# A change to a kernel

A Trainium2 kernel in raw Bass. Each change is traced through the code before it is run; then its result is given, and at the end why.

## The inputs

From the reference program:

~~~python
kernel_name = 'mk_gnn_ffn_d2_gnn_r16_70a71f'
~~~

The reference program's inputs, by name, type and shape:

~~~text
x: float32 [6250, 256]
src: int32 [100000]
dst: int32 [100000]
edge_attr_64: float32 [100000, 64]
L0_gnn_u: float32 [64, 128]
L0_gnn_W1: float32 [448, 512]
L0_gnn_b1: float32 [512]
L0_gnn_W2: float32 [512, 256]
L0_gnn_b2: float32 [256]
L0_ffn_Wr: float32 [256, 8]
L0_ffn_br: float32 [8]
L0_ffn_W1: float32 [8, 256, 512]
L0_ffn_b1: float32 [8, 512]
L0_ffn_W2: float32 [8, 512, 256]
L0_ffn_b2: float32 [8, 256]
L0_ffn_gamma: float32 [256]
L0_ffn_beta: float32 [256]
L1_gnn_W: float32 [256, 256]
L1_ffn_gate_w: float32 [256, 8]
L1_ffn_gate_b: float32 [8]
L1_ffn_w1: float32 [8, 256, 1024]
L1_ffn_b1: float32 [8, 1024]
L1_ffn_w2: float32 [8, 1024, 256]
L1_ffn_b2: float32 [8, 256]
~~~

## The kernel

This version passes the check below. Parts that the changes do not touch are left out, as marked.

~~~python
import concourse.bass as bass
from concourse import mybir
from contextlib import ExitStack
NODES, EDGES, D, DE, DG = 6250, 100000, 256, 64, 128
P = 125
T, ET = NODES // P, EDGES // P
GT = 2
G, N = T // GT, GT * P
EB = 10
B = ET // EB
K = 5
HID0, HID1, HID2 = 512, 512, 1024
E, CAP = 8, 977
SLOTS = 1000
ST = SLOTS // P
HB = B // 2
CB = (4, 12, 8, 8, 8, 20, 12, 8)
CFIRST = tuple(sum(CB[:c]) for c in range(len(CB)))
CLAST = tuple(CFIRST[c] + CB[c] - 1 for c in range(len(CB)))
GA = 14
BR = 128
TB = -(-NODES // BR)
CG = tuple(-(-((EB * P * n + TB * (BR - 1)) // BR) // GA) for n in CB)
GFIRST = tuple(sum(CG[:c]) for c in range(len(CB)))
NGA = sum(CG)
CW = DE + 1
RW = CW + 2
PB = 7
ND = 5
DB = CFIRST[ND]
CAPS = (2, 3, 2, 2, 2)
RANGES = ((288, (0, 1), 0), (352, (2,), 0), (464, (3,), 0), (304, (4,), 0), (304, (4,), 304))
SPAN = (288, 288, 352, 464, 608)
FIRST_OF = (0, 0, 2, 3, 4)
NK = 48
KD = GA * sum(CG[:ND]) + max(CAPS)
STEP_TILES = tuple(sum(CAPS[c] for c in chunks) for _, chunks, _ in RANGES)
# ... lines 38 to 45 stand in the diff
HB0 = 2 * DB
NHB = 2 * B - HB0
NB = NODES + 128
FIRST_OF_RANGE = tuple(min(r for r in range(len(RANGES)) if c in RANGES[r][1]) for c in range(ND))
MADD = tuple((r, c) for r in range(len(RANGES)) for c in RANGES[r][1])
WP = GA // 2
NV = 4
NS = 4
FAR = 65536.0
ROOT_AT = 20
XH_AT = 30
A2_AT = 42
WEIGHTS_AT = 28
ZHALF = 7
CT = ET // G
ZSEM = (0, 1, 2, 2, 3, 3, 4, 4)
HW = EB // 2
MEAN, RSTD, PROB = range(D, D + 3)
XW = D + 3
EPS = 1e-5
FMAX = 3.4028234663852886e38
class Steps:
    def __init__(self, sem=None):
        self.sem, self.base, self.k = sem, 0, 0
    def up(self):
        self.k += 1
        return 1
    def value(self):
        return self.base + self.k
def in_turns(eng, steps, body, total, head, tail, unit, first=0):
    per = 0
    for g in range(first, first + head):
        had = steps.value()
        body(g)
        per = steps.value() - had
    start = steps.value()
    with eng.Fori((first + head) // unit, (total - tail) // unit) as i:
        for s in range(unit):
            g = i * unit + s
            steps.base, steps.k = start + (g - first - head) * per, 0
            body(g, s)
            assert steps.k == per
    steps.base, steps.k = start + (total - tail - first - head) * per, 0
    for g in range(total - tail, total):
        body(g)
def turns(eng, r, turn):
    turn(r, 0)
    with eng.Fori(1, 3) as i:
        turn(r, i)
    turn(r, 3)
def uses(g, s, each):
    return g * (each // 2) + (each - s * (each // 2))
def build(nc, a, out):
    f32, f32r, bf16, i32, u32 = mybir.dt.float32, mybir.dt.float32r, mybir.dt.bfloat16, mybir.dt.int32, mybir.dt.uint32
    ALU, ACT, AX = mybir.AluOpType, mybir.ActivationFunctionType, mybir.AxisListType.X
    ctx = ExitStack()
    with ctx:
        def sb(name, shape, dt=f32):
            return ctx.enter_context(nc.sbuf_tensor(name, shape, dt))
        def sem(name):
            return ctx.enter_context(nc.semaphore(name))
        place = {}
        def area(name, shape):
            place[name] = -(-nc.sbuf_base // 32) * 32
            return sb(name, shape)
        def dram(name, rows, cols):
            return nc.dram_tensor(name, (rows, cols), f32, kind="Internal").ap()
        sorted_rows = [dram(f"sorted{c}", CG[c] * GA * BR, RW) for c in range(len(CB))]
        node_sum = [dram(f"node_sum{k}", NODES + P, D) for k in range(K)]
        hid_x = nc.dram_tensor("hid_x", (G, 128, 4 * N), f32, kind="Internal").ap()
        h_rows = dram("h_rows", NODES, D)
        h_parts = dram("h_parts", TB * BR, 2 * D)
        ends_kept = dram("ends_kept", P, 3 * ET)
        tab_kept = dram("tab_kept", BR, 2 * ND * TB + ND)
        sorted_ends = nc.dram_tensor("sorted_ends", (BR, 2, KS), f32, kind="Internal").ap()
        x3_rows = dram("x3_rows", NODES, XW)
        x_area = area("x", [128, T * D])
        x = x_area[0:P, :].rearrange("p (t d) -> p t d", t=T)
        big = area("big", [128, T * D])
        mid = area("mid", [128, 10240])
# ... lines 126 to 142 left out
        before = sb("before", [P, P])
# ... lines 144 to 198 left out
        S, o = cut(big, P, o, 2 * EB * P)
# ... lines 200 to 202 left out
        S = S.rearrange("p (s t q) -> p s t q", s=2, t=EB)
# ... lines 204 to 223 left out
        btab = big[:, 11200:11200 + 2 * ND * TB + ND]
        first_words = big[0:1, 11700:11700 + ND * TB].bitcast(i32)
# ... lines 226 to 246 left out
        keep, o = cut(mid, BR, 3200, 2 * GA * NK)
        keep = keep.rearrange("p (c t) -> p c t", c=2)
# ... lines 249 to 286 left out
        for _, c in MADD:
            m_, o = cut(mid, BR, o, TB * CAPS[c])
# ... lines 289 to 302 left out
        tab_in = ends[:, 2800:2800 + 2 * ND * TB + ND]
# ... lines 304 to 336 left out
        dst_in = [a["dst"][CFIRST[c] * EB * P:(CLAST[c] + 1) * EB * P].rearrange("(p i) -> p i", p=P) for c in range(ND)]
# ... lines 338 to 344 left out
        s_raw, s_x, s_wA, s_cst, s_wB, s_b2r = sem("raw_ends_in"), sem("x_in"), sem("wA_in"), sem("small_in"), sem("wB_in"), sem("b2rows_in")
# ... lines 346 to 352 left out
        s_keep, s_kset = sem("sorted_ends_copied"), sem("sorted_ends_placed")
# ... lines 354 to 377 left out
        s_mt = [sem(f"msg_scattered{k}") for k in range(K)]
        s_v3, s_r3, s_x3, s_t3, s_t3e, s_l3, s_l3e = sem("ln3_var"), sem("ln3_rstd"), sem("ln3_rows"), sem("ln3_T_in_psum"), sem("ln3_T_in_sbuf"), sem("gate_in_psum"), sem("gate_in_sbuf")
        s_gate, s_grk = sem("gate_args_probs_onehot_slots"), sem("gate_ranks_then_tokens_in_psum")
        s_rows, s_prob = [sem(f"x3_rows_written{i}") for i in range(2)], sem("probabilities_written")
        s_hot, s_from = sem("slot_onehots_set"), sem("slot_indices_set")
        s_xe, s_wE = [sem(f"slot_rows_in{i}") for i in range(2)], [sem(f"wE_in{i}") for i in range(2)]
        s_t5, s_t5hi, s_t5lo = sem("slots_T_in_psum"), sem("slots_T_hi"), sem("slots_T_lo")
        s_whi, s_wlo, s_h5, s_h5e, s_hhi, s_hlo = sem("wE_hi"), sem("wE_lo"), sem("ffn1_hidden_in_psum"), sem("ffn1_hidden_in_sbuf"), sem("ffn1_hidden_hi"), sem("ffn1_hidden_lo")
        s_o5, s_o5e = sem("ffn1_out_in_psum"), sem("ffn1_out_read")
        s_xn, s_y5, s_base, s_sc = sem("slot_rows_normalised"), sem("results_set"), sem("x3_written"), [sem(f"results_scattered{i}") for i in range(2)]
        s_dsel2, DSEL2 = s_aT, G
        s_adj, ADJ = s_t0, G
        s_adje, ADJE = s_t0e, G
        s_prod, PROD = s_aTe, G
        s_hin, HIN = [s_hxin[0], s_hxin[1], s_hxw], [16 * ((G + 1) // 2), 16 * (G // 2), 16 * G]
        s_radd, RADD = s_x0, G
        s_accT, ACCT = s_cmm, G
        s_upd, UPD = s_h0, 4 * G
        s_hplo, HPLO = s_h1, 2 * G
        s_endk, ENDK = s_raw, 32
        s_tabs, TABS = s_t1, G
        QN = E * ST // GT
        QE = ST // GT
        HALF = (2, 3, 6, 7)
        HALF0 = (2, 3, 6, 1)
        def chunk_of(b):
            return max(c for c in range(len(CB)) if CFIRST[c] <= b)
        def of_expert(e, es, j):
            return (e, es, j) if j < QE else (e + 1, 1 - es, j - QE)
        def weight_piece(k, w1_, w2_):
            return w1_[:, k, :] if k < 2 else w2_[:, 4 * (k - 2):4 * (k - 1), :]
        block = ctx.enter_context(nc.Block())
        @block.sync
        def _(sp):
            steps = Steps()
            def load_ends(c):
                sp.dma_start(src_i[:, CFIRST[c] * EB:(CLAST[c] + 1) * EB], src_in[c]).then_inc(s_src[min(c, 1)], 16)
                if c < ND:
                    sp.dma_start(dst_i[:, CFIRST[c] * EB:(CLAST[c] + 1) * EB], dst_in[c]).then_inc(s_src[min(c, 1)], 16)
            def load_block(b):
                c, k = chunk_of(b), b % NV
                if b >= NV:
                    sp.wait_ge(s_put[k], 16 * EB * (b // NV))
                i = (b - CFIRST[c]) * EB
                sp.dma_start(va[k][:, :, 0:DE], attr[c][:, i:i + EB, :]).then_inc(s_va[k], 16)
            def zero_region(c, j):
                sp.dma_start(sorted_z[c][:, j * GA * RW:(j + 1) * GA * RW], z[:, 0:GA * RW]).then_inc(s_zreg[ZSEM[c]], 16)
            def load_hidden(g, s=None):
                s = g % 2 if s is None else s
                if not (isinstance(g, int) and g < 2):
                    sp.wait_ge(s_h1e, g * 2 - 2)
                sp.dma_start(hx[:, s], hid_x[bass.ds(g, 1)].rearrange("a p (m n) -> p (a m) n", m=4)).then_inc(s_hxin[s], 16)
            load_ends(0)
            load_block(0)
            for c in range(1, len(CB)):
                load_ends(c)
            sp.wait_ge(s_zreg[0], 16 * CG[0])
            for b in range(1, NV):
                load_block(b)
            for j in range(ZHALF):
                zero_region(1, j)
            sp.dma_start(raw_i[:, 0], a["src"].rearrange("(c t p) -> t c p", c=8, p=P)).then_inc(s_raw, 16)
            sp.dma_start(raw_i[:, 1], a["dst"].rearrange("(c t p) -> t c p", c=8, p=P)).then_inc(s_raw, 16)
            sp.dma_start(h_parts[NODES:TB * BR, :], z[0:TB * BR - NODES, 0:2 * D]).then_inc(s_kept, 16)
            regions = [(c, j) for c in range(2, len(CB)) for j in range(CG[c])]
            for b in range(NV, B):
                load_block(b)
                for _ in range(1 + b % 2):
                    if regions:
                        zero_region(*regions.pop(0))
                if b == WEIGHTS_AT:
                    sp.wait_ge(s_rawT, 1)
                    w1 = a["L0_gnn_W1"]
                    sp.dma_start(wA1x, w1[0:D, :].rearrange("(c p) f -> p c f", p=128)).then_inc(s_wA, 16)
                    sp.dma_start(wU, w1[D + DE:D + DE + DG, :]).then_inc(s_wA, 16)
                    sp.dma_start(wA1e, w1[D:D + DE, :]).then_inc(s_wA, 16)
                    sp.dma_start(wA2, a["L0_gnn_W2"].rearrange("(c p) d -> p c d", p=128)).then_inc(s_wA, 16)
            sp.wait_ge(s_hxw, 16 * G)
            load_hidden(0)
            load_hidden(1)
# ... lines 458 to 464 stand in the diff
            sp.wait_ge(s_endk, ENDK + 16)
            sp.wait_ge(s_router, 2)
            for k in range(2):
                e = sp.value_load(rt_id[0:1, k:k + 1], min_val=0, max_val=E - 1)
                sp.dma_start(wB1[:, :, k * HID1:(k + 1) * HID1],
                             a["L0_ffn_W1"][bass.ds(e, 1)].rearrange("a (c p) f -> p (a c) f", p=128)).then_inc(s_wB, 16)
                sp.dma_start(wB2[:, 4 * k:4 * k + 4, :],
                             a["L0_ffn_W2"][bass.ds(e, 1)].rearrange("a (c p) d -> p (a c) d", p=128)).then_inc(s_wB, 16)
                with nc.allow_non_contiguous_dma(reason="a bias as a column"):
                    sp.dma_start(bB1[:, 4 * k:4 * k + 4],
                                 a["L0_ffn_b1"][bass.ds(e, 1)].rearrange("a (c p) -> p (a c)", p=128)).then_inc(s_wB, 16)
                sp.dma_start(b2rows[:, k, :], a["L0_ffn_b2"][bass.ds(e, 1)]).then_inc(s_b2r, 16)
            def store_h(g, s=None):
                if isinstance(g, int) and g == G - 2:
                    sp.wait_ge(s_oB, G)
                    sp.dma_start(ends[0:P, 0:KEPT], ends_kept).then_inc(s_back, 16)
                sp.wait_ge(s_hplo, HPLO + g + 1)
                sp.dma_start(h_v[:, bass.ds(g * GT, GT), :], h_row).then_inc(s_hw[0], 16)
                sp.dma_start(hp_v[:, bass.ds(g * GT, GT), :], h_part_r[:, :, :, :].bitcast(f32).rearrange("p t k d -> p t (k d)")).then_inc(s_hw[1], 16)
            in_turns(sp, steps, store_h, G, 2, 3, 2)
            sp.dma_start(tab_in, tab_kept).then_inc(s_back, 16)
            sp.dma_start(kept_dst, sorted_ends[:, 1, :]).then_inc(s_back, 16)
            sp.dma_start(kept_lo, sorted_ends[:, 0, :]).then_inc(s_back, 16)
            for k in range(2):
                sp.wait_ge(s_hw[k], 16 * G)
            def load_h(r, h, q, i, slot):
                if not (isinstance(i, int) and q + 12 * i < 3):
                    sp.wait_ge(s_prod, PROD + q + 12 * i - 2)
                sp.dma_start(h_in_r[:, slot].bitcast(f32).rearrange("p k d -> p (k d)"), h_parts.rearrange("(b p) d -> b p d", p=BR)[bass.ds(h, 1)].rearrange("a p d -> p (a d)")).then_inc(s_hin[slot], 16)
            def h_turn(r, i):
                for k in range(12):
                    q = r * TB + k + 1
                    load_h(r, i * 12 + k + 1, q, i, q % 3)
            def load_parts():
                for r in range(len(RANGES)):
                    load_h(r, 0, r * TB, 0, r * TB % 3)
                    turns(sp, r, h_turn)
            def load_dst(b, s=None):
                s = b % 2 if s is None else s
                if isinstance(b, int) and b < 2:
                    sp.wait_ge(s_t2, G)
                else:
                    sp.wait_ge(s_dsel, b - 1)
                sp.dma_start(rowb[:, s], a["dst"][bass.ds(b * (EB * P), EB * P)].partition_broadcast(P)
                             .rearrange("p (t q) -> p t q", t=EB)).then_inc(s_drow[s], 16)
            def load_tables(g, s=None):
                s = g % 2 if s is None else s
                if not (isinstance(g, int) and g < 2):
                    sp.wait_ge(s_fs, g - 1)
                for k in range(K):
                    sp.dma_start(tab[:, s, k], ns_v[k][:, bass.ds(g * GT, GT), :]).then_inc(s_drow[s], 16)
            with sp.If_eq(sp.to_reg(sp.value_load(in_order[0:1, 0:1], min_val=0, max_val=1)), 1):
                load_parts()
            with sp.Else():
                sp.wait_ge(s_branch, 1)
                in_turns(sp, steps, load_dst, B, 2, 2, 2)
                for k in range(K):
                    sp.wait_ge(s_mt[k], 16 * EB // K * B)
                in_turns(sp, steps, load_tables, G, 2, 3, 2)
            def store_x3(g, s=None):
                s = g % 2 if s is None else s
                n = bass.ds(g * GT, GT)
                sp.wait_ge(s_upd, UPD + g + 1)
                sp.dma_start(x3_v[:, n, 0:D], x[:, n, :]).then_inc(s_rows[s], 16)
                sp.dma_start(out_v[:, n, :], x[:, n, :]).then_inc(s_base, 16)
            in_turns(sp, steps, store_x3, G, 2, 3, 2)
            sp.wait_ge(s_gate, 2)
            with nc.allow_non_contiguous_dma(reason="three columns of the experts' rows"):
                sp.dma_start(x3_v[:, :, D:XW], row3).then_inc(s_prob, 16)
            def load_expert(e, s=None):
                s = e % 2 if s is None else s
                if isinstance(e, int) and e < 2:
                    if e == 0:
                        sp.wait_ge(s_gate, 4)
                else:
                    sp.wait_ge(s_y5, (e - 1) * QE)
                sp.dma_start(w1E[:, s], a["L1_ffn_w1"][bass.ds(e, 1)].rearrange("a (c p) f -> p (a c) f", p=128)).then_inc(s_wE[s], 16)
                sp.dma_start(w2E[:, s], a["L1_ffn_w2"][bass.ds(e, 1)].rearrange("a (c p) d -> p (a c) d", p=128)).then_inc(s_wE[s], 16)
                with nc.allow_non_contiguous_dma(reason="a bias as a column"):
                    sp.dma_start(b1E[:, s], a["L1_ffn_b1"][bass.ds(e, 1)].rearrange("a (c p) -> p (a c)", p=128)).then_inc(s_wE[s], 16)
# ... lines 545 to 549 left out
        @block.scalar
        def _(act):
            steps = Steps()
            act.wait_ge(s_start, 1)
            act.wait_ge(s_va[0], 16)
            for j in range(CG[0]):
                act.dma_start(sorted_z[0][:, j * GA * RW:(j + 1) * GA * RW], z[:, 0:GA * RW]).then_inc(s_zreg[ZSEM[0]], 16)
            def low_column(b):
                c, k, n = chunk_of(b), b % NV, slice(b * EB, (b + 1) * EB)
                if b == CFIRST[c]:
                    act.wait_ge(s_pos, c + 1)
                if b >= NV:
                    act.wait_ge(s_put[k], 16 * EB * (b // NV))
                act.activation(va[k][:, :, CW:CW + 1], src_lo[:, n].unsqueeze(2), ACT.Copy)
                if b < DB:
                    act.activation(va[k][:, :, CW + 1:RW], dst_p[:, n].unsqueeze(2), ACT.Copy)
                act.activation(to_row[k], pos[:, n], ACT.Copy).then_inc(s_col, 1)
            for b in range(NV):
                low_column(b)
            for j in range(ZHALF, CG[1]):
                act.dma_start(sorted_z[1][:, j * GA * RW:(j + 1) * GA * RW], z[:, 0:GA * RW]).then_inc(s_zreg[ZSEM[1]], 16)
            def row(name):
                return a[name].partition_broadcast(P)
            with nc.allow_non_contiguous_dma(reason="biases and u[0] as columns"):
                act.dma_start(b1A[:, :], a["L0_gnn_b1"].rearrange("(c p) -> p c", p=128)).then_inc(s_cst, 16)
                act.dma_start(u0[:, :], a["L0_gnn_u"][0:1, :].rearrange("a p -> p a")).then_inc(s_cst, 16)
            act.dma_start(b2A[:, :], row("L0_gnn_b2")).then_inc(s_cst, 16)
            act.dma_start(wr[:, :, :], a["L0_ffn_Wr"].rearrange("(c p) e -> p c e", p=128)).then_inc(s_cst, 16)
            act.dma_start(rt[:, 0, :], a["L0_ffn_br"].rearrange("(a e) -> a e", a=1)).then_inc(s_cst, 16)
            act.dma_start(gamma[:, :], row("L0_ffn_gamma")).then_inc(s_cst, 16)
            act.dma_start(beta[:, :], row("L0_ffn_beta")).then_inc(s_cst, 16)
            act.dma_start(wG[:, :, :], a["L1_gnn_W"].rearrange("(c p) e -> p c e", p=128)).then_inc(s_cst, 16)
            act.dma_start(gw[:, :, :], a["L1_ffn_gate_w"].rearrange("(c p) e -> p c e", p=128)).then_inc(s_cst, 16)
            act.dma_start(gb[:, :], row("L1_ffn_gate_b")).then_inc(s_cst, 16)
            for b in range(NV, XH_AT):
                low_column(b)
                j = b - NV
                if j < T // EB:
                    act.dma_start(x[:, j * EB:(j + 1) * EB, :], x_in[:, j * EB:(j + 1) * EB, :]).then_inc(s_x, 16)
            act.wait_ge(s_bA, 1)
            act.wait_ge(s_cst, 160)
            for m in range(4):
                i_ = act.activation(biasA[:, m:m + 1], ps[:, 5, m:m + 1], ACT.Identity, bias=b1A[:, m:m + 1])
            i_.then_inc(s_bAset, 1)
            act.wait_ge(s_bAset, 1)
            blocks = iter(range(XH_AT, B))
            def T0_copy(g, s):
                act.wait_ge(s_t0, g + 1)
                act.activation(xTg[:, s], ps[:, s, 0:2 * N].rearrange("p (c n) -> p c n", c=2), ACT.Copy).then_inc(s_t0e, 1)
            def hidden_x(g, s):
                for m in range(4):
                    act.wait_ge(s_h0, g * 4 + (m + 1))
                    act.activation(hT[:, s, m, :], ps[:, 5 + m % 2, 0:N], ACT.Identity, bias=biasA[:, m:m + 1]).then_inc(s_hx, 1)
                act.wait_ge(s_hx, g * 4 + 4)
                if g > 0:
                    act.wait_ge(s_hxw, g * 16)
                act.dma_start(hid_x[bass.ds(g, 1)].rearrange("a p (m n) -> p (a m) n", m=4), hT[:, s, 0:4, :]).then_inc(s_hxw, 16)
            for g in range(G):
                if g % 8 in (0, 2, 3, 5, 7):
                    low_column(next(blocks))
                T0_copy(g, g % 2)
                if g > 0:
                    hidden_x(g - 1, 1 - g % 2)
            hidden_x(G - 1, (G - 1) % 2)
            def load_sorted(g):
                c = max(c for c in range(len(CB)) if GFIRST[c] <= g)
                j, s = g - GFIRST[c], g % NS
                if j == 0:
                    for k in range(NV):
                        act.wait_ge(s_put[k], 16 * EB * ((CLAST[c] + 1) // NV))
                if g < NS:
                    act.wait_ge(s_cmm, G)
                else:
                    act.wait_ge(s_a2, g - NS + 1)
                act.dma_start(rows2[:, s], sorted_v[c][:, j * GA:(j + 1) * GA, :]).then_inc(s_srow[s], 16)
            def place_kept(c, part):
                r = FIRST_OF_RANGE[c]
                o_ = sum(CAPS[k] for k in RANGES[r][1] if k < c)
                to = kept[:, :, KEPT_AT[r]:KEPT_AT[r] + TB * STEP_TILES[r]].rearrange("p c (h k) -> p c h k", h=TB)
                act.wait_ge(s_keep, sum(CG[:c + 1]) + 1)
# ... lines 630 to 637 stand in the diff
                for c in range(ND):
                    if 0 <= b - KEEP_AT[c] < len(KEEP_PARTS):
                        place_kept(c, b - KEEP_AT[c])
                for _ in range(2 + b % 2):
                    if b >= A2_AT and groups[0] < sum(CG[c] for c in range(len(CB)) if CLAST[c] + NV <= b):
                        load_sorted(groups.pop(0))
            for g in groups:
                load_sorted(g)
            act.wait_ge(s_hxw, 16 * G)
            def aT_copy(g, s):
                act.wait_ge(s_aT, g + 1)
                act.activation(aT[:, s], ps[0:DE, 6, s * N:(s + 1) * N], ACT.Copy).then_inc(s_aTe, 1)
            def hidden(g, s):
                if not (isinstance(g, int) and g < 2):
                    act.wait_ge(s_o0, g - 1)
                for j in range(2):
                    act.wait_ge(s_hadd, g * 2 + (j + 1))
                    act.activation(hT[:, s, 2 * j:2 * j + 2, :], hx[:, s, 2 * j:2 * j + 2, :], ACT.Relu).then_inc(s_h1e, 1)
            def T1_copy(g, s):
                act.wait_ge(s_t1, g + 1)
                for c in range(2):
                    i_ = act.activation(xnT[:, c, bass.ds(g * N, N)], ps[:, 7, c * N:(c + 1) * N], ACT.Copy,
                                        accum_out=msum[:, c, bass.ds(g, 1)])
                i_.then_inc(s_t1e, 1)
            def mlp(g, s=None):
                fixed = isinstance(g, int)
                s = g % 2 if s is None else s
                if not (fixed and g == G - 1):
                    hidden(g + 1, 1 - s)
                if not (fixed and g >= G - 2):
                    aT_copy(g + 2, s)
                if not (fixed and g == 0):
                    T1_copy(g - 1, 1 - s)
            aT_copy(0, 0)
            aT_copy(1, 1)
            hidden(0, 0)
            act.wait_ge(s_kept, 48)
            in_turns(act, steps, mlp, G, 2, 3, 2)
            T1_copy(G - 1, (G - 1) % 2)
            act.wait_ge(s_e1, 1)
            act.activation(rt[:, 2, :], rt[:, 1, :], ACT.Exp, accum_out=rt[:, 9, 0:1]).then_inc(s_e1x, 1)
            act.wait_ge(s_e1, 2)
            act.activation(rt[:, 5, :], rt[:, 4, :], ACT.Exp, accum_out=rt[:, 9, 2:3]).then_inc(s_e1x, 1)
            act.wait_ge(s_e1, 3)
            act.activation(rt[:, 11, 0:2], rt[:, 10, 0:2], ACT.Exp, accum_out=rt[:, 9, 4:5]).then_inc(s_e1x, 1)
            act.wait_ge(s_wbc, 1)
            act.wait_ge(s_wB, 96)
            def x_hi(g, s):
                if not (isinstance(g, int) and g < 2):
                    act.wait_ge(s_hB, g * 4 - 4)
                act.activation(xB_hi[:, s], xnT[:, :, bass.ds(g * N, N)], ACT.Copy).then_inc(s_xhi, 1)
            def T2_copy(g, s):
                act.wait_ge(s_t2, g + 1)
                act.activation(xTg[:, s], ps[:, 0, 0:2 * N].rearrange("p (c n) -> p c n", c=2), ACT.Copy).then_inc(s_t2e, 1)
            def h_copy(g, s):
                act.wait_ge(s_hm, g + 1)
                if not (isinstance(g, int) and g == 0):
                    for k in range(2):
                        act.wait_ge(s_hw[k], g * 16)
                for t in range(GT):
                    act.activation(h_row[:, t], ps[0:P, 7, t * D:(t + 1) * D], ACT.Copy, scale=dis[:, bass.ds(g * GT + t, 1)])
                    i_ = act.activation(h_part_r[:, t, 0], ps[0:P, 7, t * D:(t + 1) * D], ACT.Copy, scale=dis[:, bass.ds(g * GT + t, 1)])
                i_.then_inc(s_hrow, 1)
            def hidden0(g, s):
                def hi(i):
                    act.wait_ge(s_hBe, g * 4 + (i + 1))
                    act.activation(h_hi[:, s, 2 * i:2 * i + 2, :], h0_whole[:, s, 2 * i:2 * i + 2, :], ACT.Copy).then_inc(s_hBhi, 1)
                if not (isinstance(g, int) and g < 2):
                    act.wait_ge(s_oB, g - 1)
                for i in range(4):
                    act.wait_ge(s_hB, g * 4 + (i + 1))
                    for m in (2 * i, 2 * i + 1):
                        i_ = act.activation(h0_whole[:, s, m, :], ps[:, HALF0[i], m % 2 * N:(m % 2 + 1) * N], ACT.Gelu, bias=bB1[:, m:m + 1])
                    i_.then_inc(s_hBe, 1)
                    if i:
                        hi(i - 1)
                hi(3)
            def ffn0(g, s=None):
                fixed = isinstance(g, int)
                s = g % 2 if s is None else s
# ... lines 718 to 725 left out
            for k in range(2):
                h = slice(k * HID1, (k + 1) * HID1)
                act.activation(wB1_hi[:, :, h], wB1[:, :, h], ACT.Copy).then_inc(s_wBhi, 1)
            x_hi(0, 0)
            for k in range(2):
                h = slice(4 * k, 4 * k + 4)
                act.activation(wB2_hi[:, h, :], wB2[:, h, :], ACT.Copy, scale=wcol[:, k:k + 1]).then_inc(s_wBhi, 1)
# ... lines 733 to 739 left out
            def sources(hb, slot, gathers):
                if not (isinstance(hb, int) and hb < 4):
                    act.wait_ge(s_gk[slot], gathers * (16 * HW))
                act.activation(idx4[:, slot, :], src_f[:, bass.ds((HB0 + hb) * HW, HW)], ACT.Copy).then_inc(s_idx, 1)
# ... lines 744 to 751 left out
            def adjacency_copy(r, q, i):
# ... lines 753 to 756 left out
                act.activation(adj[:, s, 0:w], ps[:, 2 + s, 0:w], ACT.Copy).then_inc(s_adje, 1)
# ... lines 758 to 774 left out
            def msg_copy(b, s=None):
# ... lines 776 to 780 left out
                act.activation(ms[:, s].rearrange("p (h t) d -> p h (t d)", h=5), ps[0:P, 0:5, :], ACT.Copy).then_inc(s_mcp, 1)
# ... lines 782 to 793 left out
            def gate_copy(g, s=None):
                s = g % 2 if s is None else s
                act.wait_ge(s_t3, g + 1)
                act.activation(xTg[:, s], ps[:, s, 0:2 * N].rearrange("p (c n) -> p c n", c=2), ACT.Copy).then_inc(s_t3e, 1)
# ... lines 798 to 800 left out
            def split_weights(e, es, k):
                act.activation(weight_piece(k, w1_hi[es], w2_hi[es]), weight_piece(k, w1E[:, es], w2E[:, es]), ACT.Copy).then_inc(s_whi, 1)
            def T5_hi(q, s):
                act.wait_ge(s_t5, q + 1)
                act.activation(xT_hi[:, s], ps[:, s, 0:2 * N].rearrange("p (c n) -> p c n", c=2), ACT.Copy).then_inc(s_t5hi, 1)
            def hidden5(q, s, es):
                fixed = isinstance(q, int)
                def hi(i):
                    act.wait_ge(s_h5e, q * 4 + (i + 1))
                    act.activation(h_hi[:, s, 2 * i:2 * i + 2, :], h_whole[:, 2 * i:2 * i + 2, :], ACT.Copy).then_inc(s_hhi, 1)
# ... lines 811 to 846 left out
        def _(pool):
# ... lines 848 to 871 left out
            def put_rows(b, k, c):
                pool.wait_ge(s_va[k], b * 4 + (16 - 4 * k))
                pool.wait_ge(s_col, b + 1)
                pool.nop(nofuse=True)
                for i in range(EB):
                    nc.gpsimd.indirect_dma_start(sorted_rows[c], bass.IndirectOffsetOnAxis(to_row[k][:, i:i + 1], 0), va[k][:, i, :], None).then_inc(s_put[k], 16)
            def put_blocks(c, first, last):
                with pool.Fori(first // NV, last // NV) as i:
# ... lines 880 to 930 left out
            def gather_in_order(hb, s=None):
# ... lines 932 to 935 left out
                pool.nop(nofuse=True)
                for i in range(HW):
                    nc.gpsimd.indirect_dma_start(mg4[:, s, i, :], None, h_rows, bass.IndirectOffsetOnAxis(idx4[:, s, i:i + 1], 0)).then_inc(s_gk[s], 16)
            def gather(b, s):
# ... lines 940 to 942 left out
                pool.nop(nofuse=True)
                for i in range(EB):
                    nc.gpsimd.indirect_dma_start(mg[:, s, i, :], None, h_rows, bass.IndirectOffsetOnAxis(idx_a[:, s, i:i + 1], 0)).then_inc(s_gk[2 * s + i // HW], 16)
            def messages(b, s=None):
# ... lines 947 to 950 left out
                for i in range(EB):
# ... lines 952 to 954 left out
                    pool.nop(nofuse=True)
# ... lines 956 to 974 left out
            def scatter_results(q, es, j):
                pool.wait_ge(s_y5, q + 1)
                pool.nop(nofuse=True)
# ... lines 978 to 983 left out
            def expert(e, es=None):
                fixed = isinstance(e, int)
                es = e % 2 if es is None else es
                for j in range(QE):
# ... lines 988 to 992 left out
                    if not (fixed and e == E - 1):
                        if j == 0:
                            pool.wait_ge(s_from, e + 2)
                            pool.nop(nofuse=True)
# ... lines 997 to 1001 left out
            pool.nop(nofuse=True)
            for j in range(QE):
                if j >= 2:
                    pool.wait_ge(s_xe[j % 2], 16 * GT)
                    pool.nop(nofuse=True)
# ... lines 1007 to 1012 left out
        def _(dve):
# ... lines 1014 to 1018 left out
            def settle_fixed():
                settle()
                dve.nop(nofuse=True)
# ... lines 1022 to 1037 left out
            def positions(c):
# ... lines 1039 to 1044 left out
                dve.wait_ge(s_src[min(c, 1)], 16 * (len(CB) + ND - 2) if c else 32)
                if c < ND:
# ... lines 1047 to 1100 left out
                if c < ND:
                    v.tensor_copy(btab[:, c * TB:(c + 1) * TB], ps[:, 4, 64:64 + TB]).then_inc(s_dve, st.up())
                    v.tensor_scalar(btab[:, (ND + c) * TB:(ND + c + 1) * TB], ps[:, 4, 128:128 + TB], float(GFIRST[c] * GA), None, ALU.add).then_inc(s_dve, st.up())
# ... lines 1104 to 1124 left out
            def x_stats(b, s=None):
                tiles = b * 5
                dve.nop(nofuse=True)
# ... lines 1128 to 1147 left out
            for c in range(ND):
# ... lines 1149 to 1152 left out
            v.tensor_scalar(bk_ge[0:1, 0:ND * TB], btab[0:1, 0:ND * TB], float(min(CAPS)), None, ALU.is_gt).then_inc(s_dve, st.up())
            settle()
            v.tensor_scalar(bk_ge[0:1, TB:2 * TB], btab[0:1, TB:2 * TB], float(CAPS[1]), None, ALU.is_gt).then_inc(s_dve, st.up())
            settle()
            v.tensor_reduce(bk_ge[0:1, 250:251], bk_ge[0:1, 0:ND * TB], AX, ALU.add).then_inc(s_dve, st.up())
            dve.wait_ge(s_schp, 1)
            for c in range(ND):
                v.tensor_copy(btab[:, 2 * ND * TB + c:2 * ND * TB + c + 1], ps[:, 3, 2 * CFIRST[c]:2 * CFIRST[c] + 1]).then_inc(s_dve, st.up())
# ... lines 1161 to 1165 left out
            for first, last, span in [(CFIRST[c], CLAST[c] + 1, SPAN[c]) for c in range(ND)] + [(DB, B, WN)]:
                n = slice(first * EB, last * EB)
# ... lines 1168 to 1197 left out
            def sorted_hot(g, s=None, kept=True):
# ... lines 1199 to 1202 left out
                if kept:
                    v.tensor_copy(keep[:, :, bass.ds(g * GA, GA)], rows2[:, s, :, CW:RW].rearrange("p t c -> p c t")).then_inc(s_keep, 1)
# ... lines 1205 to 1209 left out
            in_turns(dve, Steps(), sorted_hot_late, NGA, 0, NGA % NS, NS, first=NK)
# ... lines 1211 to 1240 left out
            def ln_stats(rows, s, stat_, mv_, var_, ready, meanwhile=None):
                dve.nop(nofuse=True)
# ... lines 1243 to 1391 left out
            def add_range(r):
                w = RANGES[r][0]
                word = dve.value_load(range_words[0:1, r:r + 1], min_val=0, max_val=NB - w)
                word = nc.s_assert_within(word, 0, NB - w, skip_runtime_bounds_check_because="a range is set to end at NB at most")
# ... lines 1396 to 1420 left out
            def in_order_sums():
# ... lines 1422 to 1424 left out
                for r, (w, chunks, off) in enumerate(RANGES):
                    base = tab_in[:, 2 * ND * TB + chunks[0]:2 * ND * TB + chunks[0] + 1]
                    v.tensor_scalar(range_words[0:1, r:r + 1], base[0:1, :], float(off), None, ALU.add).then_inc(s_tabs, sorted_.up())
                    v.tensor_scalar(less_base[:, r:r + 1], base, -1.0, -(FARM + off + 1.0), ALU.mult, ALU.add).then_inc(s_tabs, sorted_.up())
                for k, (r, c) in enumerate(MADD):
                    v.tensor_tensor(to_rel[k], tab_in[:, c * TB:(c + 1) * TB].unsqueeze(2).to_broadcast([BR, TB, CAPS[c]]),
                                    iota_f[:, 0:CAPS[c]].unsqueeze(1).to_broadcast([BR, TB, CAPS[c]]), ALU.is_gt).then_inc(s_tabs, sorted_.up())
# ... lines 1432 to 1435 left out
                for k, (r, c) in enumerate(MADD):
                    o_ = sum(CAPS[j] for j in RANGES[r][1] if j < c)
                    n = STEP_TILES[r]
                    v.tensor_tensor(dst_rel[:, REL_AT[r]:REL_AT[r] + TB * n].rearrange("p (h k) -> p h k", h=TB)[:, :, o_:o_ + CAPS[c]],
                                    kept_dst[:, KEPT_AT[r]:KEPT_AT[r] + TB * n].rearrange("p (h k) -> p h k", h=TB)[:, :, o_:o_ + CAPS[c]],
# ... lines 1441 to 1475 left out
            def sum_tables(g, s, turn):
                c = unsorted
                dve.wait_ge(s_drow[s], turn * (16 * K) + 16 * (B // 2))
                for k in range(1, K):
                    o_ = acc[:, bass.ds(g * GT, GT), :] if k == K - 1 else yb[:, s]
                    v.tensor_tensor(o_, tab[:, s, 0] if k == 1 else yb[:, s], tab[:, s, k], ALU.add).then_inc(
# ... lines 1482 to 1511 left out
            def gate_group(g, s=None):
# ... lines 1513 to 1515 left out
                dve.nop(nofuse=True)
# ... lines 1517 to 1532 left out
            def tt(o_, i0, i1, op):
                v.tensor_tensor(o_, i0, i1, op).then_inc(s_dve, st.up())
                settle()
            def ts(o_, i0, c1, c2, op0, op1=ALU.bypass):
                v.tensor_scalar(o_, i0, c1, c2, op0, op1).then_inc(s_dve, st.up())
                settle()
            def red(o_, i_, op):
                v.tensor_reduce(o_, i_, AX, op).then_inc(s_dve, st.up())
# ... lines 1541 to 1669 left out
        def _(pe):
            steps = Steps()
            mm, tr = nc.tensor.matmul, nc.tensor.transpose
            def bucket_products(c):
# ... lines 1674 to 1680 left out
                if c < ND:
# ... lines 1682 to 1741 left out
            def bucket_sums(g, s=None):
# ... lines 1743 to 1746 left out
                for i in range(GA):
                    o_ = pe.snap(pairs[i // 2] >> 12 if i % 2 else pairs[i // 2] & 4095)
                    o_ = nc.s_assert_within(o_, 0, 7 * 512, skip_runtime_bounds_check_because="a bucket's place is at most that of the last")
                    i_ = mm(banks[:, bass.ds(o_, CW)], node_hot[:, s % 2, i, :], rows2[:, s, i, 0:CW], start=False, stop=True, skip_group_check=True)
                i_.then_inc(s_a2, 1)
            in_turns(pe, steps, bucket_sums, NGA, NS, NGA % NS, NS)
            def means_T(g, s):
# ... lines 1754 to 1758 left out
                pe.nop(nofuse=True)
# ... lines 1760 to 1831 left out
            def hidden0(g, s):
                pe.wait_ge(s_xlo, g + 1)
                for i in range(4):
                    if not (isinstance(g, int) and g == 0):
                        pe.wait_ge(s_hBe, g * 4 + (i - 3))
                    for m in (2 * i, 2 * i + 1):
                        f = slice(m * 128, (m + 1) * 128)
                        o_ = ps[:, HALF0[i], m % 2 * N:(m % 2 + 1) * N]
                        for c in range(2):
                            mm(o_, wB1_hi[:, c, f], xB_hi[:, s, c, :], start=(c == 0), stop=False)
                            mm(o_, wB1_hi[:, c, f], xB_lo[:, s, c, :], start=False, stop=False)
                            i_ = mm(o_, wB1_lo[:, c, f], xB_hi[:, s, c, :], start=False, stop=(c == 1))
                    i_.then_inc(s_hB, 1)
            def ffn0(g, s=None):
# ... lines 1846 to 1859 left out
                for t in range(GT):
                    rows, o_ = slice(t * P, (t + 1) * P), ps[0:P, 4 + s, t * D:(t + 1) * D]
                    for m in range(8):
                        mm(o_, h_hi[:, s, m, rows], wB2_hi[:, m, :], start=(m == 0), stop=False)
                        mm(o_, h_hi[:, s, m, rows], wB2_lo[:, m, :], start=False, stop=False)
                        i_ = mm(o_, h0_lo[:, s, m, rows], wB2_hi[:, m, :], start=False, stop=(m == 7))
# ... lines 1866 to 1883 left out
            def adjacency(r, q, i):
                w, chunks, _ = RANGES[r]
                s, n = q % 2, sum(CAPS[c] for c in chunks)
# ... lines 1887 to 1892 left out
            def products(r, q, i, first=False, last=False):
# ... lines 1894 to 1896 left out
                for c in range(2):
                    for k in range(2):
                        i_ = mm(ps[:, c, 0:w], h_in_r[:, slot, k, c * 128:(c + 1) * 128], adj[:, s, 0:w], start=(first and k == 0), stop=(last and k == 1))
                i_.then_inc(s_prod, 1)
            def sum_turn(r, i):
                for m in range(4):
                    for k in range(3 * m, 3 * m + 3):
                        q = r * TB + k + 1
                        adjacency(r, q, i)
                        products(r, q - 1, i, first=(isinstance(i, int) and i == 0 and k == 0))
# ... lines 1907 to 1921 left out
            def msg_sums(b, s, turns, first=False):
# ... lines 1923 to 1925 left out
                if not first:
# ... lines 1927 to 1937 left out
            with pe.Else():
                msg_sums(0, 0, 1, first=True)
# ... lines 1940 to 1981 left out
            def hidden5(q, s, es):
                pe.wait_ge(s_t5lo, q + 1)
                for i in range(4):
                    if not (isinstance(q, int) and q == 0):
                        pe.wait_ge(s_h5e, q * 4 + (i - 3))
                    for m in (2 * i, 2 * i + 1):
                        f = slice(m * 128, (m + 1) * 128)
                        for c in range(2):
                            o_ = ps[:, HALF[i], m % 2 * N:(m % 2 + 1) * N]
                            mm(o_, w1_hi[es][:, c, f], xT_hi[:, s, c, :], start=(c == 0), stop=False)
                            mm(o_, w1_hi[es][:, c, f], xT_lo[:, s, c, :], start=False, stop=False)
                            i_ = mm(o_, w1_lo[:, es, c, f], xT_hi[:, s, c, :], start=False, stop=(c == 1))
                    i_.then_inc(s_h5, 1)
            def out5(q, s, es):
# ... lines 1996 to 1999 left out
                for t in range(GT):
                    rows, o_ = slice(t * P, (t + 1) * P), ps[0:P, 4 + s, t * D:(t + 1) * D]
                    for m in range(8):
                        mm(o_, h_hi[:, s, m, rows], w2_hi[es][:, m, :], start=(m == 0), stop=False)
                        mm(o_, h_hi[:, s, m, rows], w2_lo[:, es, m, :], start=False, stop=False)
                        i_ = mm(o_, h_lo[:, s, m, rows], w2_hi[es][:, m, :], start=False, stop=(m == 7))
# ... lines 2006 to 2042 left out
~~~

## The check

Each version is built for the chip and then run in the instruction-level simulator with its race detector on. The run must end, and the outputs must be finite and agree with the reference within bounds. A version can fail by a data race, a semaphore race, a deadlock, NaN or inf, wrong values, a read of memory that it has not written, or a refusal by the build. The simulator fills memory that was never written with NaN and refuses most reads of bytes that still belong to an earlier tile.

## Change 1, to the kernel above

~~~diff
--- before.py
+++ after.py
@@ -38,8 +38,8 @@
 KEPT_AT = tuple(TB * sum(STEP_TILES[:r]) for r in range(len(RANGES) - 1)) + (TB * sum(STEP_TILES[:len(RANGES) - 2]),)
 REL_AT = tuple(TB * sum(STEP_TILES[:r]) for r in range(len(RANGES)))
 KS = TB * sum(STEP_TILES[:-1])
-KEEP_AT = (50, 56, 60, 65, 69)
-KEEP_PARTS = ((0, 13), (13, 25), (25, 37), (37, 49))
+KEEP_AT = (50, 56, 62, 68, 74)
+KEEP_PARTS = ((0, 8), (8, 16), (16, 24), (24, 32), (32, 40), (40, 49))
 assert GA * NK >= KD
 FARM = 131072.0
 WN = 96
@@ -458,7 +458,7 @@
             sp.wait_ge(s_sched, 1)
             sp.dma_start(ends_kept, ends[0:P, 0:KEPT]).then_inc(s_kept, 16)
             sp.dma_start(tab_kept, btab).then_inc(s_kept, 16)
-            sp.wait_ge(s_kset, ND * len(KEEP_PARTS))
+            sp.wait_ge(s_kset, ND * TB)
             sp.dma_start(sorted_ends, kept).then_inc(s_endk, 16)
             in_turns(sp, steps, load_hidden, G, 0, 3, 2, first=2)
             sp.wait_ge(s_kept, 48)
@@ -630,8 +630,7 @@
                 with act.Fori(*KEEP_PARTS[part]) as h:
                     first = act.value_load(first_words[0:1, bass.ds(c * TB + h, 1)], min_val=0, max_val=KD - CAPS[c])
                     first = nc.s_assert_within(first, 0, KD - CAPS[c], skip_runtime_bounds_check_because="a bucket starts at a tile of its chunk")
-                    act.activation(to[:, :, bass.ds(h, 1), o_:o_ + CAPS[c]].rearrange("p c a k -> p c (a k)"), keep[:, :, bass.ds(first, CAPS[c])], ACT.Copy)
-                act.nop(nofuse=True).then_inc(s_kset, 1)
+                    act.activation(to[:, :, bass.ds(h, 1), o_:o_ + CAPS[c]].rearrange("p c a k -> p c (a k)"), keep[:, :, bass.ds(first, CAPS[c])], ACT.Copy).then_inc(s_kset, 1)
             groups = list(range(NGA))
             for b in blocks:
                 low_column(b)
~~~

### Trace

1. Hunks in order.
 - `KEEP_AT` goes from (50, 56, 60, 65, 69) to (50, 56, 62, 68, 74), and `KEEP_PARTS` from four ranges to six. Both steer when `place_kept(c, part)` runs on the ScalarE queue.
 - The sync wait goes from `ND * len(KEEP_PARTS)` = 20 to `ND * TB` on `s_kset`.
 - In the `Fori` body the activation now carries `.then_inc(s_kset, 1)`, and the trailing `act.nop(nofuse=True).then_inc(s_kset, 1)` is gone.

2. Constants. TB = ceil(6250/128) = 49. B = ET // EB: ET = 100000/125 = 800, EB = 10, so B = 80. CB sums to 80. CFIRST = (0, 4, 16, 24, 32, 40, 60, 72); CLAST = (3, 15, 23, 31, 39, 59, 71, 79). DB = CFIRST[5] = 40.

3. Coverage of h. The new parts are (0,8), (8,16), (16,24), (24,32), (32,40), (40,49): lengths 8+8+8+8+8+9 = 49. Every h in 0..48 is met once.

4. Are all parts called? `blocks = iter(range(XH_AT, B))` starts at 30. The G loop consumes one when g % 8 is in (0, 2, 3, 5, 7). T = 50, GT = 2, G = 25: three full cycles give 15, and g = 24 gives 1, so 16 blocks, 30..45. The later `for b in blocks` runs b = 46..79. Chunk 0 uses b = 50..55, chunk 1 56..61, chunk 2 62..67, chunk 3 68..73, chunk 4 74..79. The last, 74 + 5 = 79, is B - 1, so the sixth part of chunk 4 runs. All 30 calls happen.

5. Count. Each `Fori` trip issues one activation with +1: 49 per chunk, 5 chunks, 245. The wait is 5 * 49 = 245. The final count meets it exactly. Can 245 be reached early? It is the total of all increments, all from one engine, so only when every one has fired. Whether a semaphore may hold 245 is also asked: `s_put` waits at 16 * 10 * 20 = 3200, so 245 is smaller than values in use.

6. The removed nop. PSUM page of the Trainium skill: a sequencer-only nop's increment may fire while the earlier engine instruction is in flight, and increments on the producing instruction fire on completion. The new form therefore gives the sync DMA `sp.dma_start(sorted_ends, kept)` a true completion signal for each write of `kept`. The nop held no wait, so no wait goes with it.

7. Deadlock through the wait `act.wait_ge(s_keep, sum(CG[:c + 1]) + 1)` inside `place_kept`. CG: EB*P = 1250, TB*127 = 6223. n = 4: 11223 // 128 = 87, ceil(87/14) = 7. n = 12: 21223 // 128 = 165, 12. n = 8: 16223 // 128 = 126, 9. So CG starts 7, 12, 9, 9, 9: prefix sums 7, 19, 28, 37, 46, and the waits are for 8, 20, 29, 38, 47. `keep` is copied for groups below NK = 48 by the printed `kept=True` default and the `first=NK` late loop, so 47 is reachable in total.

8. Were these groups loaded by the same queue before the wait? ScalarE itself issues `load_sorted`. From b = 46, each b pops 2 or 3, but only groups below the sum over chunks with CLAST[c] + 4 <= b. At b = 46..49: c with CLAST <= 42, so chunks 0..4, limit 46. Pops: 46:2, 47:3, 48:2, 49:3, giving 10 before b = 50. Need 8: met. Before b = 56: 6 more blocks give 15, total 25; need 20: met. Before b = 62: total 40; need 29: met. Before b = 68: limit 46 until CLAST 59 + 4 = 63; b = 62 brings 42, b = 63 45, with CG[5]: 31223 // 128 = 243, 18, limit 64. b = 64..67 brings 55; need 38: met. Before b = 74: 70 by count, capped at 64; need 47: met. The new starts are the same or later, so these waits have more slack.

9. Does `load_sorted` deadlock on `s_a2`? That depends on PE and DVE consuming, which do not wait on `s_kset` in the printed lines. Sync waits on `s_kset` after `load_block(b)` for all b has been issued, so the low_column/put chain is not held by it.

10. Later placement against reuse: `first_words` lies in `big` at 11700, `keep` in `mid`. Does anything overwrite `keep`, `kept` or `big` by b = 79? After b = 79 ScalarE proceeds to `hidden` and so on. `load_hidden` for g >= 2 follows the sync wait on 245. Writers of `S` or of `big` in the omitted lines are gated there; `xnT` and `hx` homes are unprinted. `mlp` is behind `act.wait_ge(s_kept, 48)`, which the sync queue issues before `s_kset`, but ScalarE order puts it after all `place_kept` instructions. DVE reuse of `keep`'s bytes cannot be seen; the last old part ran at b = 72, the new at 79.

11. Operand legality. The activation's operands, `to[...]` and `keep[...]`, are unchanged; only an increment is added. `value_load` indices stay at c * 49 + h, at most 4 * 49 + 48 = 244, within ND * TB = 245 words.

12. Weighing. Coverage, the count of 245, the load order and the completion signal all close. The riskiest access is the DMA read of `kept` after the last part at b = 79; `sp.wait_ge(s_kset, ND * TB)` closes it, as it needs every activation complete. What remains is the later reads of `keep` and `first_words` against unprinted reuse of their bytes, for which no printed line shows a fault. The forecast is a pass.

Verdict before the run: it passes the check (chance of passing: 77 in 100).

### Result

The version passed the check. It also gave the right result on a Trainium2 chip.

## Why change 1 passed

A near version failed with a data race:

~~~text
RaceCondition: Single-core race (core 0)
READ(mid) without proper synchronization with prior op WRITE(mid) which is Activation instruction #642, but this READ is only synchronized with Activation instructions through #641. The current op is SDMA packets on HWDGE queue of SP (qSPDynamicHW) engines 0,1,2,3,4,5,6,7,8,9,10,11,12,13,14,15 (#177 on engine 0).
Prior Instruction I-3432 : ACT Activation out=[dt.float32@mid_set:R[Activation_tmp_3430][[10240, 128], [539, 2], [1, 2]]] in=[dt.float32@mid_set:R[Activation_tmp_3422][[10240, 128], [672, 2], [1, 2]], 0, 1, 0] func=ActivationFunctionType.Copy 
[cut]
~~~

From that version to this one:

~~~diff
--- before.py
+++ after.py
@@ -459,5 +459,5 @@
             sp.dma_start(ends_kept, ends[0:P, 0:KEPT]).then_inc(s_kept, 16)
             sp.dma_start(tab_kept, btab).then_inc(s_kept, 16)
-            sp.wait_ge(s_kset, ND * len(KEEP_PARTS))
+            sp.wait_ge(s_kset, ND * TB)
             sp.dma_start(sorted_ends, kept).then_inc(s_endk, 16)
             in_turns(sp, steps, load_hidden, G, 0, 3, 2, first=2)
@@ -631,6 +631,5 @@
                     first = act.value_load(first_words[0:1, bass.ds(c * TB + h, 1)], min_val=0, max_val=KD - CAPS[c])
                     first = nc.s_assert_within(first, 0, KD - CAPS[c], skip_runtime_bounds_check_because="a bucket starts at a tile of its chunk")
-                    act.activation(to[:, :, bass.ds(h, 1), o_:o_ + CAPS[c]].rearrange("p c a k -> p c (a k)"), keep[:, :, bass.ds(first, CAPS[c])], ACT.Copy)
-                act.nop(nofuse=True).then_inc(s_kset, 1)
+                    act.activation(to[:, :, bass.ds(h, 1), o_:o_ + CAPS[c]].rearrange("p c a k -> p c (a k)"), keep[:, :, bass.ds(first, CAPS[c])], ACT.Copy).then_inc(s_kset, 1)
             groups = list(range(NGA))
             for b in blocks:
~~~

The delicate place is the tail of the kept-tile placement. With `KEEP_AT` = (…, 74) and six parts, the last `place_kept` runs at b = 74 + 5 = 79, the last block, so no later low column stands between it and `sp.dma_start(sorted_ends, kept)`.

The near version has the same schedule but counts with `act.nop(nofuse=True).then_inc(s_kset, 1)`. Its message says the SP queue's READ of `mid` is synchronized through Activation #641 while #642, which writes `mid`, is not. The output step 539 matches `KS` = 49 × 11, so the pair is likely a `to[...]` copy and the `sorted_ends` DMA. The PSUM page of the Trainium skill gives the rule: a nop's increment may fire while the engine instruction before it is in flight, whereas one on the producing instruction fires on completion. Here each copy carries `.then_inc(s_kset, 1)`, and the wait is for `ND * TB` = 245, every copy.

The first kernel had the same nop, but its last part ran at b = 69 + 3 = 72. Block 79's load waits for `s_put` of block 75, whose `put_rows` waits `s_col` ≥ 76, incremented by a ScalarE activation queued after those copies. That queue is strict FIFO, by the skill.

The trace in hindsight. The forecast was right. Step 6 decided it, with step 5: the nop's increment is no completion signal, the activation's is, and 245 is the full count. 

Recounted: parts 8+8+8+8+8+9 = 49; blocks 30..45 go in the G loop; groups loaded before b = 50, 56, 62, 68 and 74 are 10, 25, 40, 55 and 64, against needs of 8, 20, 29, 38 and 47.

Step 6 did not say why the first kernel's nop was harmless, which is the s_put/s_col chain up to block 75.

Steps 7, 9 and 10 leaned partly on left-out lines. The pass settles, for the simulator, that the waits are met and that nothing reuses `keep` or `kept` too early; the correct chip run agrees with this for that run.

To carry over. When work moves later in a queue, check whether a completion signal placed on a trailing nop was covered only by later instructions on that engine; the increment belongs on the producing instruction, with the waiter's count recomputed.
